# A change to a kernel

A Trainium2 kernel in raw Bass. Each change is traced through the code before it is run; then its result is given, and at the end why.

## The inputs

From the reference program:

~~~python
kernel_name = 'mk_macaron_d1_jaxref_r8_828cc2'
~~~

The reference program's inputs, by name, type and shape:

~~~text
L0_attn_x: float32 [2, 1024, 128]
L0_attn_W_q: float32 [128, 128]
L0_attn_W_k: float32 [128, 128]
L0_attn_W_v: float32 [128, 128]
L0_attn_W_o: float32 [128, 128]
L0_ffn_w_gate: float32 [352, 128]
L0_ffn_w_up: float32 [352, 128]
L0_ffn_w_down: float32 [128, 352]
~~~

## The kernel

This version passes the check below. Parts that the changes do not touch are left out, as marked.

~~~python
from contextlib import ExitStack
import numpy as np
import concourse.bass as bass
from concourse import mybir
ALU = mybir.AluOpType
ACT = mybir.ActivationFunctionType
AX = mybir.AxisListType
F32 = mybir.dt.float32
BF16 = mybir.dt.bfloat16
U32 = mybir.dt.uint32
I32 = mybir.dt.int32
P = 128
B, L, D = 2, 1024, 128
NT = L // P
H, DH = 16, 8
F = 352
QB = 16
G = 4
NG = H // G
FP = 88
FJ = 2 * F // FP
FK = [128, 128, F - 256]
# ... lines 23 to 29 stand in the diff
KS = KR + 3
VG = G * DH
VB = NG * NT * VG
# ... lines 33 to 38 left out
class Chain:
    def __init__(self, engine, sem):
        self.engine, self.sem, self.before, self.n = engine, sem, 0, 0
        engine.sem_clear(sem)
    def wait(self, lane=0):
        if self.n:
            self.engine.wait_ge(self.sem, self.before + lane + 1)
    def step(self, lanes, op):
        for k, lane in enumerate(lanes):
            self.wait(k)
            op(lane).then_inc(self.sem, 1)
        self.before, self.n = self.n, self.n + len(lanes)
def program(nc, x, wgu, wd, wqkv, wo, rope, ident, ident16, ones16, out):
    ctx = ExitStack()
    with ctx:
        def sb(name, shape, dt=F32):
            return ctx.enter_context(nc.sbuf_tensor(name, shape, dt))
        def sem(name):
            return ctx.enter_context(nc.semaphore(name))
        parts_dram = nc.dram_tensor("parts_dram", [2, B * H * HR, L], BF16, kind="Internal").ap()
        shift_dram = nc.dram_tensor("shift_dram", [3, B * H, L], BF16, kind="Internal").ap()
        X = sb("X", [P, (B * NT + 3) * D])
# ... lines 61 to 67 left out
        id32 = sb("id32", [P, P])
        id16 = sb("id16", [P, P], BF16)
        minus_half = sb("minus_half", [P, 1])
        eps = sb("eps", [P, 1])
        wt0 = sb("wt0", [P, FJ * D])
        wt1 = sb("wt1", [P, FJ * D])
        wscale = sb("wscale", [P, 2, 64])
        stats = sb("stats", [P, NS, 6])
        moments = sb("moments", [P, NS, 2])
# ... lines 77 to 82 stand in the diff
        th = sb("th", [P, NS, F])
        hq = sb("hq", [P, NS, F])
        hT = sb("hT", [P, NS, 3, D])
        qk_cos = sb("qk_cos", [P, NS, 2 * D])
        qk_sin = sb("qk_sin", [P, NS, 2 * D])
        rest = sb("rest", [P, NS, 2 * D])
        parts = sb("parts", [P, NS, 2 * H, 3, DH], BF16)
# ... lines 90 to 95 left out
        V = sb("V", [P, B * VB])
# ... lines 97 to 102 left out
        A = sb("A", [P, B * NT * D])
# ... lines 104 to 107 left out
        row_max16 = sb("row_max16", [P, 3, NT], BF16)
        ps = [ctx.enter_context(nc.psum_tensor(f"ps{i}", [P, 2, 512], F32)) for i in range(4)]
        x_loaded, w_loaded, const_loaded = sem("x_loaded"), sem("w_loaded"), sem("const_loaded")
# ... lines 111 to 116 stand in the diff
        th_ready, hq_ready, hT_psum, hT_ready, y_ready = sem("th_ready"), sem("hq_ready"), sem("hT_psum"), sem("hT_ready"), sem("y_ready")
        x_updated = sem("x_updated")
        moments2_ready, rstd2_ready = sem("moments2_ready"), sem("rstd2_ready")
        xn2_ready, xn2T_psum, xn2T_ready, qkv_ready = sem("xn2_ready"), sem("xn2T_psum"), sem("xn2T_ready"), sem("qkv_ready")
        qk_ready, v_copied, split_chain, parts_ready = sem("qk_ready"), sem("v_copied"), sem("split_chain"), sem("parts_ready")
        partsT_psum, partsT_ready, parts_stored = sem("partsT_psum"), sem("partsT_ready"), sem("parts_stored")
        ops_loaded, vop_ready = [sem("ops_loaded0"), sem("ops_loaded1")], sem("vop_ready")
        scores_ready, probs_ready, pv_done = sem("scores_ready"), sem("probs_ready"), sem("pv_done")
        o_copied, oT_psum, o_chain, attn_ready = sem("o_copied"), sem("oT_psum"), sem("o_chain"), sem("attn_ready")
        aT_psum, aT_ready, ao_ready = sem("aT_psum"), sem("aT_ready"), sem("ao_ready")
        out_stored = sem("out_stored")
        zeros_ready, rstd2_chain, staged = sem("zeros_ready"), sem("rstd2_chain"), sem("staged")
        squares_ready, norms_ready = sem("squares_ready"), sem("norms_ready")
        norm_max_ready, norm_maxT_psum, norm_top_ready = sem("norm_max_ready"), sem("norm_maxT_psum"), sem("norm_top_ready")
        choice_ready = sem("choice_ready")
        head_loaded = [sem(f"head_loaded{b}") for b in range(B)]
        head_scores = [sem(f"head_scores{b}") for b in range(B)]
        head_maxima = [sem(f"head_maxima{b}") for b in range(B)]
        head_split, head_stored = [sem(f"head_split{b}") for b in range(B)], [sem(f"head_stored{b}") for b in range(B)]
        head_chain = sem("head_chain")
        block = ctx.enter_context(nc.Block())
        def tile(at):
# ... lines 139 to 151 stand in the diff
                                                        ALU.bitwise_and, ALU.bitwise_or))
            chain.step(lanes, lambda a: v.tensor_scalar(a[5], a[5], 1.5, 2.0 ** 22, ALU.max, ALU.mult))
            chain.step(lanes, lambda a: v.scalar_tensor_tensor(out=a[4], in0=a[4], scalar=PRED, in1=a[5],
                                                               op0=ALU.mult, op1=ALU.add))
# ... lines 156 to 180 stand in the diff
        def a_copy(e, f, s, bank):
            e.wait_ge(xqT_psum, f + 1)
            copy_on(e, xT[:, s, :], bank[:, 0:P]).then_inc(xqT_ready, 1)
        def a_gate(pe, f, s, bank):
            pe.wait_ge(xqT_ready, f + 1)
            pe.matmul(bank[:, 0:F], xT[:, s, :], wguT[:, 0:F], start=True, stop=True).then_inc(g_ready, 1)
        def a_up(pe, f, s, bank):
            pe.matmul(bank[:, 0:F], xT[:, s, :], wguT[:, F:2 * F], start=True, stop=True).then_inc(u_ready, 1)
# ... lines 189 to 206 stand in the diff
                last = pe.transpose(bank[0:kk, k * P:(k + 1) * P], hq[:, s, k * P:k * P + kk], id32[:, :])
            last.then_inc(hT_psum, 1)
        def b_copy(e, f, s, bank):
            e.wait_ge(hT_psum, f + 1)
            copy_on(e, hT[:, s, 0:2, :], bank[:, 0:2 * P].rearrange("p (k n) -> p k n", k=2)).then_inc(hT_ready, 1)
            copy_on(e, hT[0:FK[2], s, 2, :], bank[0:FK[2], 2 * P:3 * P]).then_inc(hT_ready, 1)
        def b_down(pe, f, s, bank):
            pe.wait_ge(hT_ready, 2 * f + 2)
            for k, kk in enumerate(FK):
                last = pe.matmul(bank[:, 0:D], hT[0:kk, s, k, :], wdT[0:kk, k, :], start=(k == 0), stop=(k == 2))
            last.then_inc(y_ready, 1)
        def b_residual(v, at, f, bank):
            v.wait_ge(y_ready, f + 1)
            return v.scalar_tensor_tensor(out=X[:, tile(at)], in0=bank[:, 0:D], scalar=0.25, in1=X[:, tile(at)],
                                          op0=ALU.mult, op1=ALU.add)
# ... lines 222 to 235 stand in the diff
        def c_project(pe, f, s, bank):
            pe.wait_ge(xn2T_ready, f + 1)
            pe.matmul(bank[:, 0:3 * D], xT2[:, s, :], wqkv_sb[:, :], start=True, stop=True).then_inc(qkv_ready, 1)
        def d_rope(v, b, t, f, s, bank):
            c = Chain(v, d_chain)
# ... lines 241 to 251 left out
            dst = V[:, bass.ds(b * VB, VB)].rearrange("p (g c) -> p g c", g=NG)[:, :, bass.ds(t * VG, VG)]
            v.tensor_copy(dst, bank[:, 2 * D:3 * D].rearrange("p (g c) -> p g c", g=NG)).then_inc(v_copied, 1)
            v.wait_ge(d_chain, 3)
            v.tensor_tensor(qk_cos[:, s, :], qk_cos[:, s, :], qk_sin[:, s, :], ALU.add).then_inc(qk_ready, 1)
        def d_norms(v, i, f, s):
            v.wait_ge(squares_ready, f + 1)
            v.tensor_reduce(norms[:, bass.ds(i, 1), :].rearrange("p a h -> p (a h)"),
                            qk_sin[:, s, :].rearrange("p (h d) -> p h d", d=DH), AX.X, ALU.add).then_inc(norms_ready, 1)
# ... lines 260 to 272 stand in the diff
            c.wait()
            g.tensor_copy(part(2), wide(rest)).then_inc(parts_ready, 1)
            g.wait_ge(norms_ready, f + 1)
            g.tensor_tensor(shift16[:, s, :], norms[:, bass.ds(i, 1), 0:H].rearrange("p a h -> p (a h)"),
                            minus_half[:, 0:1].to_broadcast([P, H]), ALU.mult).then_inc(parts_ready, 1)
        def d_transpose(pe, f, s, bank):
            pe.wait_ge(parts_ready, 2 * f + 2)
            dst = bank.bitcast(BF16)
            rows = parts[:, s, :, :, :].rearrange("p h k d -> p (h k d)")
            for k in range(2 * RT):
                pe.transpose(dst[:, k * P:(k + 1) * P], rows[:, k * P:(k + 1) * P], id16[:, :])
            pe.transpose(dst[0:H, 2 * RT * P:(2 * RT + 1) * P], shift16[:, s, :], id16[:, :]).then_inc(partsT_psum, 1)
        def d_copy(a, i, f, bank):
            a.wait_ge(partsT_psum, f + 1)
            src = bank.bitcast(BF16)
            a.copy(partsT[:, bass.ds(i, 1), :, :].rearrange("p o k n -> p (o k) n"),
                   src[:, 0:2 * RT * P].rearrange("p (k n) -> p k n", n=P)).then_inc(partsT_ready, 1)
            a.copy(shiftT[:, bass.ds(i, 1), :].rearrange("p o n -> p (o n)"),
                   src[0:H, 2 * RT * P:(2 * RT + 1) * P]).then_inc(partsT_ready, 1)
        def d_store(sp, b, t, i):
            sp.wait_ge(partsT_ready, 2 * i + 2)
            cols = bass.ds(t * P, P)
            src = partsT[:, bass.ds(i, 1), :, :].rearrange("p o k n -> p (o k) n")
            for qk in range(2):
                dst = parts_dram[qk, bass.ds(b * (H * HR), H * HR), cols].rearrange("(k p) n -> p k n", p=P)
                sp.dma_start(dst, src[:, qk * RT:(qk + 1) * RT, :]).then_inc(parts_stored, 16)
            dst = shift_dram[0, bass.ds(b * H, H), cols]
            sp.dma_start(dst, shiftT[:, bass.ds(i, 1), :].rearrange("p o n -> p (o n)")).then_inc(parts_stored, 16)
        def w_stage(g, i, s):
            g.tensor_copy(A_stage[:, s, :], A[:, tile(i)]).then_inc(staged, 1)
        def w_transpose(pe, i, s, bank):
            pe.wait_ge(staged, i + 1)
            pe.transpose(bank[:, 0:P], A_stage[:, s, :], id32[:, :]).then_inc(aT_psum, 1)
        def w_copy(a, i, s, bank):
            a.wait_ge(aT_psum, i + 1)
            a.copy(xT2[:, s, :], bank[:, 0:P]).then_inc(aT_ready, 1)
        def w_project(pe, i, s, bank):
            pe.wait_ge(aT_ready, i + 1)
            pe.matmul(bank[:, 0:D], xT2[:, s, :], wo_sb[:, :], start=True, stop=True).then_inc(ao_ready, 1)
        def w_residual(v, at, i, s, bank):
# ... lines 313 to 327 stand in the diff
        misc = ps[3]
        @block.sync
        def _(sp):
            for b in range(B):
                sp.dma_start(X[:, (1 + b * NT) * D:(1 + (b + 1) * NT) * D],
                             x[b].rearrange("(p t) d -> p (t d)", t=NT)).then_inc(x_loaded, 16)
            sp.dma_start(wgu_sb[:, :].rearrange("p (j k) -> p j k", j=FJ),
                         wgu.rearrange("(j p) k -> p j k", p=FP)).then_inc(w_loaded, 16)
            sp.dma_start(wd_sb[:, :], wd).then_inc(w_loaded, 16)
            sp.wait_ge(zeros_ready, 1)
            for k in range(1, 3):
# ... lines 339 to 347 stand in the diff
                    return view.rearrange("(h r) n -> r h n", r=HR)[r0:r0 + count]
                for j in range(3):
# ... lines 350 to 353 left out
                sp.dma_start(Qop[par][KR:KS, :, :], shift_dram[:, bass.ds(n * G, G), :]).then_inc(ops_loaded[par], 16)
# ... lines 355 to 369 left out
            for b in range(B):
# ... lines 371 to 394 left out
                if b == 1:
                    sp.wait_ge(x_updated, NT)
                    dst = out[0].rearrange("(p t) d -> p (t d)", t=NT)
                    sp.dma_start(dst[:, 0:(NT - 1) * D], X[:, D:NT * D]).then_inc(out_stored, 16)
# ... lines 399 to 409 stand in the diff
        @block.gpsimd
        def _(g):
            g.memset(zeros16[:, :], 0.0).then_inc(zeros_ready, 1)
            g.memset(minus_half[:, :], -0.5).then_inc(consts_set, 1)
            g.memset(eps[:, :], EPS).then_inc(consts_set, 1)
            g.memset(X[:, 0:D], 0.0).then_inc(consts_set, 1)
            g.memset(X[:, (B * NT + 1) * D:(B * NT + 3) * D], 0.0).then_inc(consts_set, 1)
            for par in range(2):
# ... lines 418 to 439 stand in the diff
                g.tensor_copy(Vop[par][:, :, :, 0:DH], src).then_inc(vop_ready, 1)
            g.wait_ge(v_copied, NT)
            with g.Fori(0, 2) as m:
                for k in range(PER_LOOP):
                    if k % 2 == 0:
                        group_v(m * 2 + k // 2, k // 2)
                    U = m * PER_LOOP + k
# ... lines 447 to 450 left out
            g.wait_ge(v_copied, B * NT)
            g.wait_ge(attn_ready, ATTN_FREE + UNITS)
            with g.Fori(0, 2) as m:
                for k in range(PER_LOOP):
                    if k % 2 == 0:
                        group_v(m * 2 + (NG + k // 2), k // 2)
                    U = m * PER_LOOP + k
# ... lines 458 to 501 stand in the diff
                                ALU.max).then_inc(norm_max_ready, 1)
                v.wait_ge(norm_maxT_psum, b + 1)
                v.tensor_reduce(norm_top[:, b:b + 1], misc[0:1, 1, 0:P], AX.X, ALU.max).then_inc(norm_top_ready, 1)
# ... lines 505 to 537 left out
            with v.Fori(0, 2) as m:
                for k in range(PER_LOOP):
                    U = m * PER_LOOP + k
                    c_apply(v, U + (NT + 1), U + NT, k % 2)
                    if k:
                        copy_o(U - 1, (k - 1) % 2)
                    c_copy(v, U + NT, k % 2, misc[:, 1, :])
                    a_copy(v, U + (NT + 1), (k + 1) % 2, misc[:, 0, :])
# ... lines 546 to 553 stand in the diff
                    c_normalise(v, U + (NT + 2), U + (NT + 1), (k + 1) % 2, misc[:, 1, :])
                copy_o(m * PER_LOOP + (PER_LOOP - 1), 1)
                divide(0, 0, m * 2 + 1, m * PER_LOOP + (PER_LOOP - 1), 1)
            choose_shift(1)
            a_copy(v, B * NT + 1, 1, misc[:, 0, :])
            with v.Fori(0, 2) as m:
                for k in range(PER_LOOP):
                    U = m * PER_LOOP + k
# ... lines 562 to 589 stand in the diff
            a.dma_start(wqkv_sb[:, :], wqkv).then_inc(const_loaded, 16)
            a.dma_start(rope_sb[:, :], rope).then_inc(const_loaded, 16)
# ... lines 592 to 594 left out
            for h in range(2):
                a.copy(wguT[:, h * F:(h + 1) * F], ps[0][:, h, 0:F]).then_inc(wT_copied, 1)
# ... lines 597 to 614 stand in the diff
                if pr == 0:
                    a.wait_ge(pv_done, n0 * (2 * NT) + (k * NT + st + 1))
# ... lines 617 to 619 left out
            with a.Fori(0, 2) as m:
                for k in range(PER_LOOP):
                    U = m * PER_LOOP + k
# ... lines 623 to 629 left out
            with a.Fori(0, 2) as m:
                for k in range(PER_LOOP):
                    U = m * PER_LOOP + k
                    for st in range(NT):
                        exps(m * 2 + NG, k, st, 0)
                        if st == 0:
                            b_tanh(a, U + (B * NT + 1), (k + 1) % 2, misc[:, 0, :])
                        if st == 2:
                            w_copy(a, U, k % 2, misc[:, 1, :])
# ... lines 639 to 656 stand in the diff
            pe.wait_ge(wq_ready, 1)
            for j in range(FJ):
                last = pe.transpose(ps[0][:, j // 4, (j % 4) * FP:(j % 4 + 1) * FP], wgu_sb[:, j * D:(j + 1) * D],
                                    id32[0:FP, 0:FP])
            last.then_inc(wT_psum, 1)
            pe.wait_ge(wq_ready, 2)
            for k, kk in enumerate(FK):
# ... lines 664 to 688 stand in the diff
                pe.wait_ge(choice_ready, b + 1)
                with pe.If(pe.value_load(by_maximum[0:1, b:b + 1]) > 0):
                    with pe.Fori(0, H) as h:
                        pe.wait_ge(head_loaded[b], h * (16 * 12) + 16 * 12)
                        for t in range(NT):
                            if t >= 2:
                                pe.wait_ge(head_maxima[b], h * NT + (t - 1))
                            for q in range(2):
                                last = pe.matmul(ps[t % 2][:, q, :], Qop[0][0:KR, 0, t * P:(t + 1) * P],
# ... lines 698 to 774 left out
            with pe.Fori(0, 2) as m:
                def after(k, st):
# ... lines 777 to 786 left out
                    if st == 6:
                        pe.wait_ge(moments_ready, f + 2)
                        b_down(pe, f, sf, b1)
                        a_transpose(pe, f + 1, si, b0)
                    if st == 7:
                        a_gate(pe, f + 1, si, b0)
# ... lines 793 to 815 stand in the diff
    bf16 = mybir.dt.np(BF16)
    halves = np.arange(D).reshape(H, DH // 2, 2).transpose(0, 2, 1).reshape(-1)
# ... lines 818 to 840 left out
~~~

## The check

Each version is built for the chip and then run in the instruction-level simulator with its race detector on. The run must end, and the outputs must be finite and agree with the reference within bounds. A version can fail by a data race, a semaphore race, a deadlock, NaN or inf, wrong values, a read of memory that it has not written, or a refusal by the build. The simulator fills memory that was never written with NaN and refuses most reads of bytes that still belong to an earlier tile.

## Change 1, to the kernel above

~~~diff
--- before.py
+++ after.py
@@ -23,7 +23,7 @@
 QT = 4
 QC = QT * P
 SLOTS = 2
-NS = 4
+NS = 2
 KR = 9 * DH
 HR = 3 * DH
 RT = H * HR // P
@@ -77,6 +77,12 @@
         rstd = sb("rstd", [P, NS, 2])
         bscale = sb("bscale", [P, NS, 2, 32])
         xn = sb("xn", [P, NS, D])
+        stats2 = sb("stats2", [P, NS, 6])
+        moments2 = sb("moments2", [P, NS, 2])
+        rstd2 = sb("rstd2", [P, NS, 2])
+        xn2 = sb("xn2", [P, NS, D])
+        magic_a = sb("magic_a", [P, NS, D])
+        bscale_a = sb("bscale_a", [P, NS, 2, D // QB])
         magic = sb("magic", [P, NS, F])
         xT = sb("xT", [P, NS, D])
         xT2 = sb("xT2", [P, NS, D])
@@ -111,6 +117,7 @@
         w_chain, wq_ready, wT_psum, wT_copied = sem("w_chain"), sem("wq_ready"), sem("wT_psum"), sem("wT_copied")
         consts_set = sem("consts_set")
         a_chain, b_chain, c_chain, d_chain = sem("a_chain"), sem("b_chain"), sem("c_chain"), sem("d_chain")
+        xn_ready = sem("xn_ready")
         moments_ready, rstd_chain, rstd_ready = sem("moments_ready"), sem("rstd_chain"), sem("rstd_ready")
         xq_ready, xqT_psum, xqT_ready, g_ready = sem("xq_ready"), sem("xqT_psum"), sem("xqT_ready"), sem("g_ready")
         u_ready, gu_used = sem("u_ready"), sem("gu_used")
@@ -139,13 +146,13 @@
             return bass.ds(at * D, D)
         def copy_on(engine, out, in_):
             return engine.copy(out, in_) if engine is nc.scalar else engine.tensor_copy(out, in_)
-        def quantise(v, chain, lanes, n, floor, ready):
+        def quantise(v, chain, lanes):
             def blocks(t):
                 return t.rearrange("p (b k) -> p b k", k=QB)
             def wide(a):
-                return a.unsqueeze(2).to_broadcast([a.shape[0], n // QB, QB])
+                return a.unsqueeze(2).to_broadcast([a.shape[0], a.shape[1], QB])
             chain.step(lanes, lambda a: v.tensor_reduce(a[2], blocks(a[0]), AX.X, ALU.max, apply_absolute_value=True))
-            chain.step(lanes, lambda a: v.tensor_scalar(a[2], a[2], 1.0 / 6.0, floor, ALU.mult, ALU.max))
+            chain.step(lanes, lambda a: v.tensor_scalar(a[2], a[2], 1.0 / 6.0, a[6], ALU.mult, ALU.max))
             chain.step(lanes, lambda a: v.reciprocal(a[3], a[2]))
             chain.step(lanes, lambda a: v.tensor_tensor(blocks(a[4]), blocks(a[0]), wide(a[3]), ALU.mult))
             chain.step(lanes, lambda a: v.tensor_scalar(a[5].bitcast(U32), a[4].bitcast(U32), EXP_BITS, HALF_BIT,
@@ -156,25 +163,33 @@
             chain.step(lanes, lambda a: v.tensor_tensor(a[4], a[4], a[5], ALU.subtract))
             for k, a in enumerate(lanes):
                 chain.wait(k)
-                v.tensor_tensor(blocks(a[1]), blocks(a[4]), wide(a[2]), ALU.mult).then_inc(ready, 1)
-        def stats_of(v, chain, at, s, ready):
-            chain.step([0], lambda _: v.bn_stats(stats[:, s, :], X[:, tile(at)]))
-            chain.wait()
-            v.bn_aggr(moments[:, s, :], stats[:, s, :]).then_inc(ready, 1)
+                v.tensor_tensor(blocks(a[1]), blocks(a[4]), wide(a[2]), ALU.mult).then_inc(a[7], 1)
         def a_stats(v, at, s):
-            stats_of(v, Chain(v, a_chain), at, s, moments_ready)
-        def a_quantise(v, tiles):
             c = Chain(v, a_chain)
-            v.wait_ge(rstd_ready, tiles[-1][1] + 1)
-            c.step(tiles, lambda t: v.tensor_scalar(xn[:, t[2], :], X[:, tile(t[0])], moments[:, t[2], 0:1],
-                                                    rstd[:, t[2], 1:2], ALU.subtract, ALU.mult))
-            quantise(v, c, [(xn[:, s, :], xn[:, s, :], bscale[:, s, 0, 0:D // QB], bscale[:, s, 1, 0:D // QB],
-                             xn[:, s, :], magic[:, s, 0:D]) for _, _, s in tiles], D, 1e-12, xq_ready)
-        def pool_rstd(g, f, s, stats_ready, chain, ready):
+            c.step([0], lambda _: v.bn_stats(stats[:, s, :], X[:, tile(at)]))
+            c.wait()
+            v.bn_aggr(moments[:, s, :], stats[:, s, :]).then_inc(moments_ready, 1)
+        def a_lane(s):
+            return (xn[:, s, :], xn[:, s, :], bscale_a[:, s, 0, :], bscale_a[:, s, 1, :], xn[:, s, :], magic_a[:, s, :],
+                    1e-12, xq_ready)
+        def b_lane(s):
+            n = F // QB
+            return (th[:, s, :], hq[:, s, :], bscale[:, s, 0, 0:n], bscale[:, s, 1, 0:n], th[:, s, :], magic[:, s, :],
+                    2e-12, hq_ready)
+        def a_normalise(v, at, f, s):
+            v.wait_ge(rstd_ready, f + 1)
+            v.tensor_scalar(xn[:, s, :], X[:, tile(at)], moments[:, s, 0:1], rstd[:, s, 1:2],
+                            ALU.subtract, ALU.mult).then_inc(xn_ready, 1)
+        def a_quantise(v, at, f, s):
+            c = Chain(v, a_chain)
+            a_normalise(v, at, f, s)
+            v.wait_ge(xn_ready, f + 1)
+            quantise(v, c, [a_lane(s)])
+        def pool_rstd(g, f, s, m, r, stats_ready, chain, ready):
             g.wait_ge(stats_ready, f + 1)
-            g.tensor_tensor(rstd[:, s, 0:1], moments[:, s, 1:2], eps[:, :], ALU.add).then_inc(chain, 1)
+            g.tensor_tensor(r[:, s, 0:1], m[:, s, 1:2], eps[:, :], ALU.add).then_inc(chain, 1)
             g.wait_ge(chain, f + 1)
-            g.tensor_tensor(rstd[:, s, 1:2], rstd[:, s, 0:1], minus_half[:, :], ALU.pow).then_inc(ready, 1)
+            g.tensor_tensor(r[:, s, 1:2], r[:, s, 0:1], minus_half[:, :], ALU.pow).then_inc(ready, 1)
         def a_transpose(pe, f, s, bank):
             pe.wait_ge(xq_ready, f + 1)
             pe.transpose(bank[:, 0:P], xn[:, s, :], id32[:, :]).then_inc(xqT_psum, 1)
@@ -189,18 +204,27 @@
         def b_tanh(a, f, s, bank):
             a.wait_ge(g_ready, f + 1)
             a.activation(th[:, s, :], bank[:, 0:F], ACT.Tanh, scale=0.5).then_inc(th_ready, 1)
-        def b_hidden(v, tiles):
-            c = Chain(v, b_chain)
-            v.wait_ge(th_ready, tiles[-1][0] + 1)
-            v.wait_ge(u_ready, tiles[-1][0] + 1)
-            c.step(tiles, lambda t: v.scalar_tensor_tensor(out=th[:, t[1], :], in0=th[:, t[1], :], scalar=1.0,
-                                                           in1=t[2][:, 0, 0:F], op0=ALU.add, op1=ALU.mult))
-            for k, (f, s, banks) in enumerate(tiles):
-                c.wait(k)
-                v.tensor_tensor(th[:, s, :], th[:, s, :], banks[:, 1, 0:F], ALU.mult).then_inc(gu_used, 1)
-            v.wait_ge(gu_used, tiles[-1][0] + 1)
-            quantise(v, c, [(th[:, s, :], hq[:, s, :], bscale[:, s, 0, 0:F // QB], bscale[:, s, 1, 0:F // QB],
-                             th[:, s, :], magic[:, s, :]) for _, s, _ in tiles], F, 2e-12, hq_ready)
+        def b_products(v, c, f, s, banks):
+            v.wait_ge(th_ready, f + 1)
+            c.step([0], lambda _: v.scalar_tensor_tensor(out=th[:, s, :], in0=th[:, s, :], scalar=1.0,
+                                                         in1=banks[:, 0, 0:F], op0=ALU.add, op1=ALU.mult))
+            v.wait_ge(u_ready, f + 1)
+            c.wait()
+            v.tensor_tensor(th[:, s, :], th[:, s, :], banks[:, 1, 0:F], ALU.mult).then_inc(gu_used, 1)
+        def b_hidden(v, f, s, banks):
+            b_products(v, Chain(v, b_chain), f, s, banks)
+            c = Chain(v, a_chain)
+            v.wait_ge(gu_used, f + 1)
+            quantise(v, c, [b_lane(s)])
+        def b_hidden_a_quantise(v, f, s, banks, at2, f2, s2, between=None):
+            b_products(v, Chain(v, b_chain), f, s, banks)
+            a_normalise(v, at2, f2, s2)
+            if between:
+                between()
+            c = Chain(v, a_chain)
+            v.wait_ge(gu_used, f + 1)
+            v.wait_ge(xn_ready, f2 + 1)
+            quantise(v, c, [b_lane(s), a_lane(s2)])
         def b_transpose(pe, f, s, bank):
             pe.wait_ge(hq_ready, f + 1)
             for k, kk in enumerate(FK):
@@ -222,14 +246,16 @@
         def c_normalise(v, at, f, s, bank):
             c = Chain(v, c_chain)
             c.step([0], lambda _: b_residual(v, at, f, bank))
-            stats_of(v, c, at, s, moments2_ready)
+            c.step([0], lambda _: v.bn_stats(stats2[:, s, :], X[:, tile(at)]))
+            c.wait()
+            v.bn_aggr(moments2[:, s, :], stats2[:, s, :]).then_inc(moments2_ready, 1)
         def c_apply(v, at, f, s):
             v.wait_ge(rstd2_ready, f + 1)
-            v.tensor_scalar(xn[:, s, :], X[:, tile(at)], moments[:, s, 0:1], rstd[:, s, 1:2],
+            v.tensor_scalar(xn2[:, s, :], X[:, tile(at)], moments2[:, s, 0:1], rstd2[:, s, 1:2],
                             ALU.subtract, ALU.mult).then_inc(xn2_ready, 1)
         def c_transpose(pe, f, s, bank):
             pe.wait_ge(xn2_ready, f + 1)
-            pe.transpose(bank[:, 0:P], xn[:, s, :], id32[:, :]).then_inc(xn2T_psum, 1)
+            pe.transpose(bank[:, 0:P], xn2[:, s, :], id32[:, :]).then_inc(xn2T_psum, 1)
         def c_copy(e, f, s, bank):
             e.wait_ge(xn2T_psum, f + 1)
             copy_on(e, xT2[:, s, :], bank[:, 0:P]).then_inc(xn2T_ready, 1)
@@ -260,13 +286,15 @@
         def d_squares(g, f, s):
             g.wait_ge(qk_ready, f + 1)
             g.tensor_tensor(qk_sin[:, s, :], qk_cos[:, s, :], qk_cos[:, s, :], ALU.mult).then_inc(squares_ready, 1)
-        def d_split(g, i, f, s):
-            c = Chain(g, split_chain)
+        def d_split(g, i, f, s, between=None):
             def part(k):
                 return parts[:, s, :, k, :]
             def wide(t):
                 return t[:, s, :].rearrange("p (h d) -> p h d", d=DH)
+            c = Chain(g, split_chain)
             c.step([0], lambda _: g.tensor_copy(part(0), wide(qk_cos)))
+            if between:
+                between()
             c.step([0], lambda _: g.tensor_tensor(wide(rest), wide(qk_cos), part(0), ALU.subtract))
             c.step([0], lambda _: g.tensor_copy(part(1), wide(rest)))
             c.step([0], lambda _: g.tensor_tensor(wide(rest), wide(rest), part(1), ALU.subtract))
@@ -313,15 +341,16 @@
             c = Chain(v, a_chain)
             v.wait_ge(ao_ready, i + 1)
             c.step([0], lambda _: v.tensor_tensor(X[:, tile(at)], X[:, tile(at)], bank[:, 0:D], ALU.add))
-            stats_of(v, c, at, s, moments_ready)
-        def pair(p):
-            return 2 * p, 2 * p + 1
-        def skewed(stages):
-            for step in range(NS // 2 + len(stages) - 1):
-                for lag, stage in enumerate(stages):
-                    if 0 <= step - lag < NS // 2:
-                        stage(step - lag)
-        ROUNDS = NT // NS
+            c.step([0], lambda _: v.bn_stats(stats[:, s, :], X[:, tile(at)]))
+            c.wait()
+            v.bn_aggr(moments[:, s, :], stats[:, s, :]).then_inc(moments_ready, 1)
+        def over_tiles(engine, step, first, last):
+            for t in range(first, 2):
+                step(t, t % 2)
+            with engine.Fori(0, last // 2 - 1) as r:
+                for k in range(2):
+                    step(r * 2 + (2 + k), k)
+        LAST_F = B * NT + NT + 2
         ATTN_FREE = 2
         UNITS = 2 * NG
         PER_LOOP = 4
@@ -339,9 +368,8 @@
                 sp.dma_start(shift_dram[k], zeros16[:, :]).then_inc(parts_stored, 16)
             for par in range(2):
                 sp.dma_start(Kop[par][KR:KS, :, :], ones16).then_inc(ops_loaded[par], 16)
-            with sp.Fori(0, ROUNDS) as r:
-                for s in range(NS):
-                    d_store(sp, 0, r * NS + s, r * NS + s)
+            with sp.Fori(0, NT) as t:
+                d_store(sp, 0, t, t)
             def load_group(n, par):
                 def rows(qk, r0, count):
                     view = parts_dram[qk, bass.ds(n * (G * HR), G * HR), :]
@@ -399,11 +427,9 @@
                     sp.wait_ge(x_updated, NT + 1)
                     sp.dma_start(dst[:, (NT - 1) * D:NT * D], X[:, NT * D:(NT + 1) * D]).then_inc(out_stored, 16)
             dst = out[1].rearrange("(p t) d -> p (t d)", t=NT)
-            with sp.Fori(0, ROUNDS) as r:
-                for s in range(NS):
-                    t = r * NS + s
-                    sp.wait_ge(x_updated, t + (NT + 2))
-                    sp.dma_start(dst[:, bass.ds(t * D, D)], X[:, tile(t + (NT + 1))]).then_inc(out_stored, 16)
+            with sp.Fori(0, NT) as t:
+                sp.wait_ge(x_updated, t + (NT + 2))
+                sp.dma_start(dst[:, bass.ds(t * D, D)], X[:, tile(t + (NT + 1))]).then_inc(out_stored, 16)
             sp.wait_ge(out_stored, 16 * (NT + 2))
             for par in range(2):
                 sp.wait_ge(ops_loaded[par], 16 + 16 * 13 * 3 * B)
@@ -418,22 +444,21 @@
                 g.memset(Vop[par][:, :, :, :], 1.0).then_inc(consts_set, 1)
             g.wait_ge(consts_set, 6)
             def rstd_1(f, s):
-                pool_rstd(g, f, s, moments_ready, rstd_chain, rstd_ready)
+                pool_rstd(g, f, s, moments, rstd, moments_ready, rstd_chain, rstd_ready)
             def rstd_2(f, s):
-                pool_rstd(g, f, s, moments2_ready, rstd2_chain, rstd2_ready)
-            with g.Fori(0, ROUNDS) as r:
-                base = r * NS
-                skewed([
-                    lambda p: [rstd_1(base + s, s) for s in pair(p)],
-                    lambda p: None,
-                    lambda p: None,
-                    lambda p: [rstd_2(base + s, s) for s in pair(p)],
-                    lambda p: None,
-                    lambda p: [d_squares(g, base + s, s) for s in pair(p)] + [d_split(g, base + s, base + s, s) for s in pair(p)],
-                ])
-            rstd_1(NT, 0)
-            rstd_2(NT, 0)
-            rstd_1(NT + 1, 1)
+                pool_rstd(g, f, s, moments2, rstd2, moments2_ready, rstd2_chain, rstd2_ready)
+            rstd_1(0, 0)
+            rstd_1(1, 1)
+            rstd_1(2, 0)
+            rstd_2(0, 0)
+            rstd_1(3, 1)
+            def tile_step(t, k):
+                d_squares(g, t - 2, k)
+                d_split(g, t - 2, t - 2, k, between=lambda: (rstd_2(t - 1, 1 - k), rstd_1(t + 2, k)))
+            over_tiles(g, tile_step, 2, NT)
+            for t in range(NT - 2, NT):
+                d_squares(g, t, t % 2)
+                d_split(g, t, t, t % 2, between=lambda: rstd_2(t + 1, (t + 1) % 2))
             def group_v(n, par):
                 g.wait_ge(pv_done, n * (2 * NT) + SLOTS)
                 src = V[:, bass.ds(n * (NT * VG), NT * VG)].rearrange("p (t h d) -> p t h d", t=NT, h=G)
@@ -458,44 +483,52 @@
                     w_stage(g, U, k % 2)
                     rstd_1(U + (B * NT + 2), k % 2)
             g.wait_ge(attn_ready, ATTN_FREE + 2 * UNITS)
-            with g.Fori(0, ROUNDS) as r:
-                base = r * NS
-                skewed([
-                    lambda p: [w_stage(g, base + (NT + s), s) for s in pair(p)],
-                    lambda p: [rstd_1(base + (B * NT + NT + 2 + s), s) for s in pair(p)],
-                ])
+            for j in range(3):
+                w_stage(g, NT + j, j % 2)
+                rstd_1(LAST_F + j, j % 2)
+            def last_step(t, k):
+                w_stage(g, t + (NT + 3), (k + 1) % 2)
+                rstd_1(t + (LAST_F + 3), (k + 1) % 2)
+            over_tiles(g, last_step, 0, NT - 4)
+            last_step(NT - 4, 0)
         @block.vector
         def _(v):
             wc = Chain(v, w_chain)
             v.wait_ge(w_loaded, 32)
             quantise(v, wc, [(wgu_sb[:, :], wgu_sb[:, :], wscale[0:FP, 0, :], wscale[0:FP, 1, :], wt0[0:FP, :],
-                              wt1[0:FP, :])], FJ * D, 1e-12, wq_ready)
+                              wt1[0:FP, :], 1e-12, wq_ready)])
             v.wait_ge(wq_ready, 1)
             wc = Chain(v, w_chain)
             quantise(v, wc, [(wd_sb[:, :], wd_sb[:, :], wscale[:, 0, 0:F // QB], wscale[:, 1, 0:F // QB],
-                              wt0[:, 0:F], wt1[:, 0:F])], F, 1e-12, wq_ready)
+                              wt0[:, 0:F], wt1[:, 0:F], 1e-12, wq_ready)])
             v.wait_ge(x_loaded, 16 * B)
             v.wait_ge(const_loaded, 16 * 5)
-            with v.Fori(0, ROUNDS) as r:
-                base = r * NS
-                skewed([
-                    lambda p: [a_stats(v, base + (1 + s), s) for s in pair(p)],
-                    lambda p: a_quantise(v, [(base + (1 + s), base + s, s) for s in pair(p)]),
-                    lambda p: b_hidden(v, [(base + s, s, ps[s]) for s in pair(p)]),
-                    lambda p: [c_normalise(v, base + (1 + s), base + s, s, ps[s][:, 1, :]) for s in pair(p)],
-                    lambda p: [c_apply(v, base + (1 + s), base + s, s) for s in pair(p)],
-                    lambda p: [d_rope(v, 0, base + s, base + s, s, ps[s][:, 1, :]) for s in pair(p)],
-                    lambda p: [d_norms(v, base + s, base + s, s) for s in pair(p)],
-                ])
-            v.wait_ge(consts_set, 6)
-            a_stats(v, NT + 1, 0)
-            a_quantise(v, [(NT + 1, NT, 0)])
-            a_copy(v, NT, 0, misc[:, 0, :])
-            b_hidden(v, [(NT, 0, misc)])
-            b_copy(v, NT, 0, misc[:, 0, :])
-            c_normalise(v, NT + 1, NT, 0, misc[:, 1, :])
-            a_stats(v, NT + 2, 1)
-            a_quantise(v, [(NT + 2, NT + 1, 1)])
+            for t in range(2):
+                a_stats(v, 1 + t, t)
+            for t in range(2):
+                a_normalise(v, 1 + t, t, t)
+            c = Chain(v, a_chain)
+            v.wait_ge(xn_ready, 2)
+            quantise(v, c, [a_lane(0), a_lane(1)])
+            def tile_step(t, k, first=False):
+                a_stats(v, t + 3, k)
+                b_hidden_a_quantise(v, t, k, ps[k], t + 3, t + 2, k,
+                                    between=None if first else lambda: c_apply(v, t, t - 1, 1 - k))
+                if not first:
+                    d_rope(v, 0, t - 1, t - 1, 1 - k, ps[2 + (1 - k)][:, 1, :])
+                c_normalise(v, t + 1, t, k, ps[k][:, 1, :])
+                if not first:
+                    d_norms(v, t - 1, t - 1, 1 - k)
+            tile_step(0, 0, first=True)
+            over_tiles(v, tile_step, 1, NT)
+            b_products(v, Chain(v, b_chain), NT, 0, ps[0])
+            c_apply(v, NT, NT - 1, 1)
+            c = Chain(v, a_chain)
+            v.wait_ge(gu_used, NT + 1)
+            quantise(v, c, [b_lane(0)])
+            d_rope(v, 0, NT - 1, NT - 1, 1, ps[3][:, 1, :])
+            d_norms(v, NT - 1, NT - 1, 1)
+            c_normalise(v, NT + 1, NT, 0, ps[0][:, 1, :])
             def choose_shift(b):
                 v.wait_ge(norms_ready, (b + 1) * NT)
                 v.tensor_reduce(norm_max[:, b:b + 1], norms[:, b * NT:(b + 1) * NT, :], AX.XY,
@@ -546,8 +579,7 @@
                     d_rope(v, 1, U, U + NT, k % 2, misc[:, 1, :])
                     a_stats(v, U + (NT + 3), k % 2)
                     d_norms(v, U + NT, U + NT, k % 2)
-                    a_quantise(v, [(U + (NT + 3), U + (NT + 2), k % 2)])
-                    b_hidden(v, [(U + (NT + 1), (k + 1) % 2, misc)])
+                    b_hidden_a_quantise(v, U + (NT + 1), (k + 1) % 2, misc, U + (NT + 3), U + (NT + 2), k % 2)
                     if k:
                         divide(0, 0, m * 2 + (k - 1) // 2, U - 1, (k - 1) % 2)
                     b_copy(v, U + (NT + 1), (k + 1) % 2, misc[:, 0, :])
@@ -562,28 +594,37 @@
                     u = U + UNITS
                     if k:
                         copy_o(u - 1, (k - 1) % 2)
-                    b_hidden(v, [(U + (B * NT + 1), (k + 1) % 2, misc)])
+                    b_hidden(v, U + (B * NT + 1), (k + 1) % 2, misc)
                     w_residual(v, U + 1, U, k % 2, misc[:, 1, :])
                     if k:
                         divide(1, 0, m * 2 + (k - 1) // 2, u - 1, (k - 1) % 2)
-                    a_quantise(v, [(U + 1, U + (B * NT + 2), k % 2)])
+                    a_quantise(v, U + 1, U + (B * NT + 2), k % 2)
                     a_copy(v, U + (B * NT + 2), k % 2, misc[:, 0, :])
                     b_residual(v, U, U + (B * NT + 1), misc[:, 1, :]).then_inc(x_updated, 1)
                 copy_o(m * PER_LOOP + (UNITS + PER_LOOP - 1), 1)
                 divide(1, 0, m * 2 + 1, m * PER_LOOP + (UNITS + PER_LOOP - 1), 1)
-            f = B * NT + 1 + NT
-            b_hidden(v, [(f, 1, misc)])
-            b_residual(v, NT, f, misc[:, 1, :]).then_inc(x_updated, 1)
-            with v.Fori(0, ROUNDS) as r:
-                base = r * NS
-                f0 = base + (B * NT + NT + 2)
-                at = base + (NT + 1)
-                skewed([
-                    lambda p: [w_residual(v, at + s, base + (NT + s), s, ps[s][:, 1, :]) for s in pair(p)],
-                    lambda p: a_quantise(v, [(at + s, f0 + s, s) for s in pair(p)]),
-                    lambda p: b_hidden(v, [(f0 + s, s, ps[s]) for s in pair(p)]),
-                    lambda p: [b_residual(v, at + s, f0 + s, ps[s][:, 1, :]).then_inc(x_updated, 1) for s in pair(p)],
-                ])
+            b_hidden(v, LAST_F - 1, 1, misc)
+            w_residual(v, NT + 1, NT, 0, ps[2][:, 1, :])
+            b_residual(v, NT, LAST_F - 1, misc[:, 1, :]).then_inc(x_updated, 1)
+            w_residual(v, NT + 2, NT + 1, 1, ps[3][:, 1, :])
+            for t in range(2):
+                a_normalise(v, NT + 1 + t, LAST_F + t, t)
+            c = Chain(v, a_chain)
+            v.wait_ge(xn_ready, LAST_F + 2)
+            quantise(v, c, [a_lane(0), a_lane(1)])
+            def residual(t, k):
+                b_residual(v, t + (NT + 1), t + LAST_F, ps[k][:, 1, :]).then_inc(x_updated, 1)
+            def last_step(t, k, first=False):
+                w_residual(v, t + (NT + 3), t + (NT + 2), k, ps[2 + k][:, 1, :])
+                if not first:
+                    residual(t - 1, 1 - k)
+                b_hidden_a_quantise(v, t + LAST_F, k, ps[k], t + (NT + 3), t + (LAST_F + 2), k)
+            last_step(0, 0, first=True)
+            over_tiles(v, last_step, 1, NT - 2)
+            for t in range(NT - 2, NT):
+                residual(t - 1, (t - 1) % 2)
+                b_hidden(v, t + LAST_F, t % 2, ps[t % 2])
+            residual(NT - 1, 1)
         @block.scalar
         def _(a):
             a.dma_start(id32[:, :], ident).then_inc(const_loaded, 16)
@@ -597,18 +638,23 @@
             a.wait_ge(wT_psum, 2)
             a.copy(wdT[:, 0:2, :], ps[1][:, 0, 0:2 * P].rearrange("p (k n) -> p k n", k=2)).then_inc(wT_copied, 1)
             a.copy(wdT[0:FK[2], 2, :], ps[1][0:FK[2], 0, 2 * P:3 * P]).then_inc(wT_copied, 1)
-            with a.Fori(0, ROUNDS) as r:
-                base = r * NS
-                skewed([
-                    lambda p: [a_copy(a, base + s, s, ps[s][:, 0, :]) for s in pair(p)],
-                    lambda p: [b_tanh(a, base + s, s, ps[s][:, 0, :]) for s in pair(p)],
-                    lambda p: [b_copy(a, base + s, s, ps[s][:, 0, :]) for s in pair(p)],
-                    lambda p: [c_copy(a, base + s, s, ps[s][:, 0, :]) for s in pair(p)],
-                    lambda p: None,
-                    lambda p: None,
-                    lambda p: [d_copy(a, base + s, base + s, ps[s][:, 0, :]) for s in pair(p)],
-                ])
-            b_tanh(a, NT, 0, misc[:, 0, :])
+            a_copy(a, 0, 0, ps[0][:, 0, :])
+            b_tanh(a, 0, 0, ps[0][:, 0, :])
+            def tile_step(t, k, first=0):
+                if first < 2:
+                    c_copy(a, t - 1, 1 - k, ps[2 + (1 - k)][:, 0, :])
+                a_copy(a, t + 1, 1 - k, ps[1 - k][:, 0, :])
+                b_tanh(a, t + 1, 1 - k, ps[1 - k][:, 0, :])
+                if not first:
+                    d_copy(a, t - 2, t - 2, ps[2 + k][:, 0, :])
+                b_copy(a, t, k, ps[k][:, 0, :])
+            tile_step(0, 0, first=2)
+            tile_step(1, 1, first=1)
+            over_tiles(a, tile_step, 2, NT)
+            c_copy(a, NT - 1, 1, ps[3][:, 0, :])
+            d_copy(a, NT - 2, NT - 2, ps[2][:, 0, :])
+            b_copy(a, NT, 0, ps[0][:, 0, :])
+            d_copy(a, NT - 1, NT - 1, ps[3][:, 0, :])
             def exps(n0, k, st, pr):
                 kk = (k % 2) * NT + st
                 a.wait_ge(scores_ready, n0 * (4 * NT) + (k * 2 * NT + 2 * st + pr + 1))
@@ -639,18 +685,25 @@
                         if st == 5:
                             b_copy(a, U + (B * NT + 1), (k + 1) % 2, misc[:, 0, :])
                         exps(m * 2 + NG, k, st, 1)
-            f = B * NT + 1 + NT
-            b_tanh(a, f, 1, misc[:, 0, :])
-            b_copy(a, f, 1, misc[:, 0, :])
-            with a.Fori(0, ROUNDS) as r:
-                base = r * NS
-                f0 = base + (B * NT + NT + 2)
-                skewed([
-                    lambda p: [w_copy(a, base + (NT + s), s, ps[s][:, 0, :]) for s in pair(p)],
-                    lambda p: [a_copy(a, f0 + s, s, ps[s][:, 0, :]) for s in pair(p)],
-                    lambda p: [b_tanh(a, f0 + s, s, ps[s][:, 0, :]) for s in pair(p)],
-                    lambda p: [b_copy(a, f0 + s, s, ps[s][:, 0, :]) for s in pair(p)],
-                ])
+            b_tanh(a, LAST_F - 1, 1, misc[:, 0, :])
+            w_copy(a, NT, 0, ps[2][:, 0, :])
+            b_copy(a, LAST_F - 1, 1, misc[:, 0, :])
+            w_copy(a, NT + 1, 1, ps[3][:, 0, :])
+            a_copy(a, LAST_F, 0, ps[0][:, 0, :])
+            b_tanh(a, LAST_F, 0, ps[0][:, 0, :])
+            w_copy(a, NT + 2, 0, ps[2][:, 0, :])
+            def last_step(t, k):
+                a_copy(a, t + (LAST_F + 1), 1 - k, ps[1 - k][:, 0, :])
+                b_tanh(a, t + (LAST_F + 1), 1 - k, ps[1 - k][:, 0, :])
+                w_copy(a, t + (NT + 3), 1 - k, ps[2 + (1 - k)][:, 0, :])
+                b_copy(a, t + LAST_F, k, ps[k][:, 0, :])
+            over_tiles(a, last_step, 0, NT - 4)
+            last_step(NT - 4, 0)
+            for t in range(NT - 3, NT):
+                if t < NT - 1:
+                    a_copy(a, t + (LAST_F + 1), (t + 1) % 2, ps[(t + 1) % 2][:, 0, :])
+                    b_tanh(a, t + (LAST_F + 1), (t + 1) % 2, ps[(t + 1) % 2][:, 0, :])
+                b_copy(a, t + LAST_F, t % 2, ps[t % 2][:, 0, :])
         @block.tensor
         def _(pe):
             pe.wait_ge(const_loaded, 16 * 5)
@@ -664,25 +717,37 @@
                 last = pe.transpose(ps[1][0:kk, 0, k * P:(k + 1) * P], wd_sb[:, k * P:k * P + kk], id32[:, :])
             last.then_inc(wT_psum, 1)
             pe.wait_ge(wT_copied, 4)
-            with pe.Fori(0, ROUNDS) as r:
-                base = r * NS
-                skewed([
-                    lambda p: [a_transpose(pe, base + s, s, ps[s][:, 0, :]) for s in pair(p)]
-                    + [(a_gate(pe, base + s, s, ps[s][:, 0, :]), a_up(pe, base + s, s, ps[s][:, 1, :])) for s in pair(p)],
-                    lambda p: [b_transpose(pe, base + s, s, ps[s][:, 0, :]) for s in pair(p)],
-                    lambda p: [b_down(pe, base + s, s, ps[s][:, 1, :]) for s in pair(p)],
-                    lambda p: [c_transpose(pe, base + s, s, ps[s][:, 0, :]) for s in pair(p)]
-                    + [c_project(pe, base + s, s, ps[s][:, 1, :]) for s in pair(p)],
-                    lambda p: None,
-                    lambda p: [d_transpose(pe, base + s, s, ps[s][:, 0, :]) for s in pair(p)],
-                ])
-                pe.wait_ge(partsT_ready, 2 * (base + NS))
-                pe.wait_ge(v_copied, base + NS)
-            a_transpose(pe, NT, 0, misc[:, 0, :])
-            a_gate(pe, NT, 0, misc[:, 0, :])
-            a_up(pe, NT, 0, misc[:, 1, :])
-            b_transpose(pe, NT, 0, misc[:, 0, :])
-            b_down(pe, NT, 0, misc[:, 1, :])
+            a_transpose(pe, 0, 0, ps[0][:, 0, :])
+            a_gate(pe, 0, 0, ps[0][:, 0, :])
+            a_up(pe, 0, 0, ps[0][:, 1, :])
+            def tile_step(t, k, first=0):
+                ab, ab1, cd, cd1 = ps[k], ps[1 - k], ps[2 + k], ps[2 + (1 - k)]
+                if first < 2:
+                    c_transpose(pe, t - 1, 1 - k, cd1[:, 0, :])
+                a_transpose(pe, t + 1, 1 - k, ab1[:, 0, :])
+                if first < 2:
+                    c_project(pe, t - 1, 1 - k, cd1[:, 1, :])
+                a_gate(pe, t + 1, 1 - k, ab1[:, 0, :])
+                if first < 2:
+                    pe.wait_ge(moments2_ready, t)
+                a_up(pe, t + 1, 1 - k, ab1[:, 1, :])
+                if not first:
+                    d_transpose(pe, t - 2, k, cd[:, 0, :])
+                    pe.wait_ge(partsT_ready, 2 * t - 2)
+                    pe.wait_ge(v_copied, t - 1)
+                b_transpose(pe, t, k, ab[:, 0, :])
+                b_down(pe, t, k, ab[:, 1, :])
+            tile_step(0, 0, first=2)
+            tile_step(1, 1, first=1)
+            over_tiles(pe, tile_step, 2, NT)
+            c_transpose(pe, NT - 1, 1, ps[3][:, 0, :])
+            c_project(pe, NT - 1, 1, ps[3][:, 1, :])
+            d_transpose(pe, NT - 2, 0, ps[2][:, 0, :])
+            b_transpose(pe, NT, 0, ps[0][:, 0, :])
+            b_down(pe, NT, 0, ps[0][:, 1, :])
+            d_transpose(pe, NT - 1, 1, ps[3][:, 0, :])
+            pe.wait_ge(partsT_ready, 2 * NT)
+            pe.wait_ge(v_copied, NT)
             def choose_shift(b):
                 pe.wait_ge(norm_max_ready, b + 1)
                 pe.transpose(misc[0:1, 1, 0:P], norm_max[:, b:b + 1], id32[:, :]).then_inc(norm_maxT_psum, 1)
@@ -793,23 +858,39 @@
                         pe.wait_ge(x_updated, i + 1)
                         a_up(pe, f + 1, si, b1)
                 attend(1, m, after)
-            f = B * NT + 1 + NT
-            b_transpose(pe, f, 1, misc[:, 0, :])
-            b_down(pe, f, 1, misc[:, 1, :])
             pe.wait_ge(attn_ready, ATTN_FREE + 2 * UNITS)
+            w_transpose(pe, NT, 0, ps[2][:, 0, :])
+            w_project(pe, NT, 0, ps[2][:, 1, :])
+            b_transpose(pe, LAST_F - 1, 1, misc[:, 0, :])
+            b_down(pe, LAST_F - 1, 1, misc[:, 1, :])
             pe.wait_ge(x_updated, NT + 1)
-            with pe.Fori(0, ROUNDS) as r:
-                base = r * NS
-                f0 = base + (B * NT + NT + 2)
-                skewed([
-                    lambda p: [w_transpose(pe, base + (NT + s), s, ps[s][:, 0, :]) for s in pair(p)]
-                    + [w_project(pe, base + (NT + s), s, ps[s][:, 1, :]) for s in pair(p)],
-                    lambda p: [a_transpose(pe, f0 + s, s, ps[s][:, 0, :]) for s in pair(p)]
-                    + [(a_gate(pe, f0 + s, s, ps[s][:, 0, :]), a_up(pe, f0 + s, s, ps[s][:, 1, :])) for s in pair(p)],
-                    lambda p: [b_transpose(pe, f0 + s, s, ps[s][:, 0, :]) for s in pair(p)],
-                    lambda p: [b_down(pe, f0 + s, s, ps[s][:, 1, :]) for s in pair(p)],
-                ])
-                pe.wait_ge(x_updated, base + (NT + 1 + NS))
+            w_transpose(pe, NT + 1, 1, ps[3][:, 0, :])
+            w_project(pe, NT + 1, 1, ps[3][:, 1, :])
+            a_transpose(pe, LAST_F, 0, ps[0][:, 0, :])
+            a_gate(pe, LAST_F, 0, ps[0][:, 0, :])
+            a_up(pe, LAST_F, 0, ps[0][:, 1, :])
+            w_transpose(pe, NT + 2, 0, ps[2][:, 0, :])
+            w_project(pe, NT + 2, 0, ps[2][:, 1, :])
+            def gate_up(t, k, first=False):
+                a_transpose(pe, t + LAST_F, k, ps[k][:, 0, :])
+                a_gate(pe, t + LAST_F, k, ps[k][:, 0, :])
+                if not first:
+                    pe.wait_ge(x_updated, t + NT)
+                a_up(pe, t + LAST_F, k, ps[k][:, 1, :])
+            def down(t, k):
+                b_transpose(pe, t + LAST_F, k, ps[k][:, 0, :])
+                b_down(pe, t + LAST_F, k, ps[k][:, 1, :])
+            def last_step(t, k):
+                gate_up(t + 1, 1 - k)
+                w_transpose(pe, t + (NT + 3), 1 - k, ps[2 + (1 - k)][:, 0, :])
+                w_project(pe, t + (NT + 3), 1 - k, ps[2 + (1 - k)][:, 1, :])
+                down(t, k)
+            over_tiles(pe, last_step, 0, NT - 4)
+            last_step(NT - 4, 0)
+            for t in range(NT - 3, NT):
+                if t < NT - 1:
+                    gate_up(t + 1, (t + 1) % 2)
+                down(t, t % 2)
 def kernel(L0_attn_x, L0_attn_W_q, L0_attn_W_k, L0_attn_W_v, L0_attn_W_o, L0_ffn_w_gate, L0_ffn_w_up, L0_ffn_w_down):
     import concourse.bacc as bacc
     from concourse.bass_utils import run_bass_kernel_spmd
~~~

### Trace

1. Hunks in order.
- `NS` goes from 4 to 2.
- New buffers: `stats2`, `moments2`, `rstd2`, `xn2`, `magic_a`, `bscale_a`. New semaphore: `xn_ready`.
- `quantise` takes the floor and the ready semaphore from each lane (`a[6]`, `a[7]`).
- `a_normalise`, `b_products` and `b_hidden_a_quantise` replace the pairwise forms. The c stage moves to the `*2` buffers. `d_split` gains `between`.
- `over_tiles` replaces `skewed`. The sync loops run over `NT`.
- GpSimd, Vector, Scalar and Tensor get software-pipelined first and last phases. ps[0..1] serve a/b, and ps[2..3] serve c/d and w.
- Vector loses `wait_ge(consts_set, 6)`. In the main loop, b now precedes a.

2. Trip counts. With last=8, `Fori(0, last // 2 - 1)` gives r=0..2, so t=2..7. With last=6 it gives t=2..5, and with last=4 it gives t=2,3. Vector's first phase runs t=0, 1, then 2..7, which handles a-tiles f=t+2 up to 9. The main loop starts at f=U+10, so nothing is skipped. `LAST_F`=26. The second loop ends with a f=25 and b f=24, and the tail handles b f=25.

3. Chains. Does `sem_clear` meet a pending increment? `a_stats` does one step, then `c.wait()`, and its `bn_aggr` increments another semaphore. `quantise` waits for every lane (`chain.wait(k)`) before the final op, which increments `a[7]`. `b_products` waits for its single b_chain increment. So each clear finds all increments already waited for. In `b_hidden_a_quantise` the first quantise step has no chain wait, but `gu_used` f+1 and `xn_ready` f2+1 cover both inputs. `xn_ready` counts f in sequence: 0,1; 2..9; 10..17; 18..25; 26,27; and so on. The wait for LAST_F+2=28 fits.

4. Operand shapes. `wide` now uses `a.shape[1]`: 64 for wgu (1024/16), 22 for F and 8 for D. `bscale_a` is 8 wide, and the b lane slices 22 of 32. The floors 1e-12 and 2e-12 are kept. The NS buffers shrink by more than the additions add.

5. Removed `consts_set` wait. Does Vector read X tile 0, 17 or 18 unordered with the memsets? GpSimd executes `g.wait_ge(consts_set, 6)` before `rstd_1(0, 0)`, and Vector waits on `rstd_ready` before all those reads. This is ordered transitively.

6. Two-slot statistics. At step t, `a_stats(v, t + 3, k)` overwrites moments[k] of f=t. Its readers were the pool's `rstd_1(t)` (Vector waited on rstd_ready) and `a_normalise(t)` (Vector waited on xn_ready). moments2[k], written by `c_normalise(t)`, was read by `rstd_2(t-2)` and `c_apply(t-2)`. Both precede `d_rope(t-2)`, which needs qkv of that tile. rstd and rstd2 are rewritten only after the newer moments, so after their old readers.

7. xn, th, hq. `a_normalise(t+2)` writes xn[k], which Tensor read in `a_transpose(t)`. Vector has waited th_ready t+1, which follows that transpose. `b_tanh(t+1)` rewrites th[1-k]. It needs gate t+1, which Tensor issues after `b_transpose(t-1)` waited hq_ready. xn2[1-k] was read by `c_transpose(t-3)`, before the qkv waited on by `d_rope(t-3)`.

8. qk_cos with two slots. `d_rope(t-1)` overwrites qk_cos of t-3, read by `d_split(t-3)`. At step t=3 Vector has already waited rstd_ready 6. `rstd_1(5)` runs inside the pool's `d_split(1)`, after `d_split(0)`, whose qk_cos reads are chain-waited. That closes it. parts[s]: `d_split(f)` needs qkv f, projected after Tensor's `d_transpose(f-2)` and its partsT wait.

9. PSUM, first phase, Tensor step t.
- `a_transpose(t+1)` writes ps[1-k] bank 0. The hT there was copied, since `b_down(t-1)` waited hT_ready.
- `a_up` writes bank 1 after `moments2_ready` ≥ t, so after `c_normalise(t-1)` read y.
- `c_transpose(t-1)` reuses bank 0 of ps[2+(1-k)]. The previous step waited partsT_ready 2t-4, so d-tile t-3 is copied.
- `c_project` follows xn2_ready t, after `d_rope(t-3)` finished.
- `d_transpose` uses 7·128 bf16 columns, 1792 bytes, one bank. Vector's `d_rope` reads the other bank.
The Trainium skill requires separation by bank and quadrant, and these waits or distinct banks give it.

10. Deadlock, first phase. The pool reaches `rstd_1(2)` with Vector's step-0 `a_stats`, then `rstd_2(0)` after `c_normalise(0)`, then `rstd_1(3)`. Pool step t=2 runs squares(0) (qk from Vector step 1), `rstd_2(1)` (`c_normalise(1)` precedes `d_norms(0)`), then `rstd_1(4)` needing Vector step 2's opening `a_stats`. Vector reaches that because `d_norms(0)` needs only squares(0). Tensor step 2's `d_transpose(0)` then gets parts, and `b_down(2)` follows. The middle trip repeats with shifted counts. At t=7 `rstd_1(9)` matches a_stats f=9.

11. Epilogue. Pool `rstd_2(7)` precedes `c_apply(7)`. `d_split(7)` holds `rstd_2(8)`, which needs `c_normalise(8)`, which needs `b_down(8)`. Tensor issues that before `d_transpose(7)`, and Scalar puts `b_copy(8)` before `d_copy(7)`. No cycle. The final waits partsT_ready 16 and v_copied 8 free ps[3] before attention.

12. Main loops. b now waits th_ready U+10 before `a_normalise(U+10)`. The a_copy for U+9 is earlier on Vector, so that gate does not depend on the moved op. The full GpSimd and Scalar bodies there are left out. The second loop keeps its order.

13. Last phase start. GpSimd stages 8,9,10, then 11..15, with rstd 26..33. A_stage slot 0 for i=10 follows `rstd_1(27)`, which needs w_residual 9, which follows `w_transpose(8)`. Tensor: w8 in ps[2], b 25 in misc, then x_updated ≥ 9 (8 from the loop plus one, after w_residual 8), then w9 in ps[3]. Scalar's order (tanh 25, w8, b_copy 25, w9, a26) agrees, as does Vector's.

14. Last phase steady state. `gate_up(t)` waits x_updated t+8 before refilling bank 1, which is residual t-2: 9+(t-1)=t+8, exact. For t=6 this is 14, met by `residual(4)` in Vector step 5. That needs only w15 and `down(4)`, both in Tensor `last_step(4, 0)`. For t=7, 15 is met by `residual(5)` after `down(5)`. The w bank for i=t+11 is refilled after xq of t+27, which follows w_residual i=t+9. Final x_updated is 17, matching the sync loop's t+10 at t=7.

15. Weighing. No race, cycle, missing tile or unwritten read appears. The riskiest access is `d_rope` reusing a two-slot qk_cos against the pool split, closed in Vector's first-phase `tile_step` by `v.wait_ge(rstd_ready, f + 1)` inside `a_normalise`. The remaining risk lies in the main-loop lines left out. The forecast is a pass.

Verdict before the run: it passes the check (chance of passing: 86 in 100).

### Result

The version passed the check.

## Why change 1 passed

A near version deadlocked:

~~~text
DeadlockException: Deadlock detected!
simulate(): machine quiescent with 46 timeline(s) still parked — deadlock:
  core 0 I-1130: parked on SemWait { wait: SyncWait { sync_type: semaphore, id: 113, ant_name: Some("moments_ready"), wait_mode: sem_ge_imm, wait_value: Some(28), wait_reg: None }, receive_overhead_ns: 35 }
  core 0 I-2767: parked on SemWait { wait: SyncWait { sync_type: semaphore, id: 153, ant_name: Some("ao_ready"), wait_mode: sem_ge_imm, wait_value: Some(10), wait_reg: None }, receive_overhead_ns: 7 }
[cut]
~~~

From that version to this one:

~~~diff
--- before.py
+++ after.py
@@ -606,6 +606,6 @@
             b_hidden(v, LAST_F - 1, 1, misc)
             w_residual(v, NT + 1, NT, 0, ps[2][:, 1, :])
+            b_residual(v, NT, LAST_F - 1, misc[:, 1, :]).then_inc(x_updated, 1)
             w_residual(v, NT + 2, NT + 1, 1, ps[3][:, 1, :])
-            b_residual(v, NT, LAST_F - 1, misc[:, 1, :]).then_inc(x_updated, 1)
             for t in range(2):
                 a_normalise(v, NT + 1 + t, LAST_F + t, t)
@@ -687,7 +687,7 @@
                         exps(m * 2 + NG, k, st, 1)
             b_tanh(a, LAST_F - 1, 1, misc[:, 0, :])
-            for t in range(2):
-                w_copy(a, NT + t, t, ps[2 + t][:, 0, :])
+            w_copy(a, NT, 0, ps[2][:, 0, :])
             b_copy(a, LAST_F - 1, 1, misc[:, 0, :])
+            w_copy(a, NT + 1, 1, ps[3][:, 0, :])
             a_copy(a, LAST_F, 0, ps[0][:, 0, :])
             b_tanh(a, LAST_F, 0, ps[0][:, 0, :])
~~~

The likeliest place to break is the entry to the last phase, where `ps[3]` (`misc`) passes from the b stage of f=25 to w tile 9. Tensor runs w 8 and b 25, then `pe.wait_ge(x_updated, NT + 1)`, then w 9. The second loop gives `x_updated` 8. The ninth increment comes from `b_residual(v, NT, LAST_F - 1, ...)`, so that must come before anything waiting on w 9. Here Vector runs it before `w_residual(v, NT + 2, NT + 1, ...)`, and Scalar runs `b_copy(a, LAST_F - 1, ...)` before `w_copy(a, NT + 1, ...)`.

The near version reversed both orders. Its message parks one instruction on `ao_ready` 10, the wait of `w_residual` for i=9, ahead of the ninth increment. `moments_ready` 28 is Pool's `rstd_1(27)`, starved by that same residual. Scalar also formed a cycle by the code: `w_copy` 9 waits for w 9's transpose, held behind `x_updated` 9, which needs `b_down` 25 and so the `b_copy` queued behind it. The printed message lines do not show Scalar or Tensor, so their parking is likely.

The rule comes from the code: each engine's program issues in order, so a wait must not precede an increment its own producer needs. Dropping the `x_updated` wait, which guards `misc`, was not run.

On a chip. No chip run of this version is shown, and a pass in the simulator leaves that open.

The trace in hindsight. The forecast was right. Step 13 decided it: it lists Tensor's `x_updated ≥ 9` before w 9, and Scalar's "tanh 25, w8, b_copy 25, w9, a26", the order the near version broke; Vector's gets only "as does Vector's". Step 15 ranked the two-slot `qk_cos` reuse as riskiest; the near run points to the step 13 handoff instead. Step 12 rests on left-out loop bodies, and step 8 on `d_rope` lines left out. The pass settles those for the simulator only, on the check's inputs.

To carry over. When a software pipeline's prologue reuses a PSUM tensor held by the previous phase, list each engine's order around the handoff wait and check that none waits for the new occupant before doing its part in releasing the old one.
